# A change to a kernel

A Trainium2 kernel in raw Bass. Each change is traced through the code before it is run; then its result is given, and at the end why.

## The inputs

From the reference program:

~~~python
kernel_name = 'mk_lm_tower_d2_tok_ids512_r4_1322f5'
~~~

The reference program's inputs, by name, type and shape:

~~~text
x: int32 [64, 128]
L0_tok_token_table: float32 [15, 128]
L0_tok_pos_table: float32 [1024, 128]
L0_tok_row_table: float32 [30, 64]
L0_tok_col_table: float32 [30, 64]
L0_tok_w_spatial: float32 [128, 128]
L0_tok_ln_gamma: float32 [128]
L0_tok_ln_beta: float32 [128]
L0_attn_Wq: float32 [128, 1024]
L0_attn_bq: float32 [1024]
L0_attn_Wk: float32 [128, 1024]
L0_attn_bk: float32 [1024]
L0_attn_Wv: float32 [128, 1024]
L0_attn_bv: float32 [1024]
L0_attn_Wp: float32 [1024, 128]
L0_attn_bp: float32 [128]
L0_ffn_router_w: float32 [11, 128]
L0_ffn_W1: float32 [6, 128, 341]
L0_ffn_b1: float32 [6, 341]
L0_ffn_W2: float32 [6, 341, 128]
L0_ffn_b2: float32 [6, 128]
L1_attn_input_proj: float32 [128, 1024]
L1_attn_output_proj: float32 [1024, 128]
L1_attn_a_log: float32 [16]
L1_attn_b_proj: float32 [1024, 16]
L1_attn_c_proj: float32 [1024, 16]
L1_attn_dt_proj: float32 [1024]
L1_attn_skip_proj: float32 [1024]
L1_attn_amplitudes_real: float32 [2]
L1_attn_amplitudes_imag: float32 [2]
L1_attn_rotation_angles: float32 [2, 2]
L1_attn_walk_hamiltonian: float32 [2, 2]
L1_ffn_ln1_g: float32 [128]
L1_ffn_ln1_b: float32 [128]
L1_ffn_ln2_g: float32 [128]
L1_ffn_ln2_b: float32 [128]
L1_ffn_wq: float32 [128, 128]
L1_ffn_bq: float32 [128]
L1_ffn_wk: float32 [128, 128]
L1_ffn_bk: float32 [128]
L1_ffn_wv: float32 [128, 128]
L1_ffn_bv: float32 [128]
L1_ffn_wo: float32 [128, 128]
L1_ffn_bo: float32 [128]
L1_ffn_router_w: float32 [128, 8]
L1_ffn_router_b: float32 [8]
L1_ffn_w1: float32 [8, 128, 512]
L1_ffn_b1: float32 [8, 512]
L1_ffn_w2: float32 [8, 512, 128]
L1_ffn_b2: float32 [8, 128]
~~~

## The kernel

This version passes the check below. Parts that the changes do not touch are left out, as marked.

~~~python
import math
from contextlib import ExitStack
import numpy as np
import concourse.bass as bass
from concourse import mybir
F32 = mybir.dt.float32
I32 = mybir.dt.int32
ALU = mybir.AluOpType
ACT = mybir.ActivationFunctionType
X = mybir.AxisListType.X
P = 128
LN_EPS = 1e-5
# ... lines 13 to 15 left out
HEADS = 8
# ... lines 17 to 19 left out
CHUNKS = -(-FFN_ROWS // P)
# ... lines 21 to 24 left out
DK = P // HEADS
MOE_E, MOE_F = 8, 512
MOE_C = MOE_F // P
TABLE_ROWS = 96
SCALE = 1.0 / math.sqrt(P)
# ... lines 30 to 38 left out
def constants(nb):
# ... lines 40 to 71 left out
    rows = np.zeros((P, CHUNKS * P))
# ... lines 73 to 84 left out
    where, at = {}, 0
# ... lines 86 to 89 left out
def wait(eng, sem, n, own=False):
    if isinstance(n, int):
        if n > 0:
            eng.wait_ge(sem, n)
        return
    value = eng.to_reg(n)
    if own:
        eng.wait_ge(sem, 1)
    eng.wait_ge(sem, value)
def at(start, n=1):
    return bass.ds(start, n)
def build(nc, io, out, nb, where):
# ... lines 102 to 106 left out
    sorted_x = nc.dram_tensor("sorted_x", (sorted_rows, P + 1), F32).ap()
    with ExitStack() as ctx:
        def sb(name, shape, dt=F32):
            return ctx.enter_context(nc.sbuf_tensor(name, shape, dt))
        def sem(name):
            return ctx.enter_context(nc.semaphore(name))
        bank = [ctx.enter_context(nc.psum_tensor(f"bank{k}", [P, 512], F32)) for k in range(8)]
        A, B, C, D, E = bank[0:2], bank[2:4], bank[4:6], bank[6], bank[7]
        con = sb("con", [P, n_const])
        def const(name, rows=P):
            a, w = where[name]
            return con[0:rows, a:a + w]
        ident = const("ident")
        H = sb("H", [P, nb, P])
        wide = sb("wide", [P, nb * (P + 1)])
        H2 = wide[:, 0:nb * P].rearrange("p (b d) -> p b d", d=P)
        named = wide[:].rearrange("p (b d) -> p b d", d=P + 1)
        neg_half = sb("neg_half", [P, 1])
        w1 = sb("w1", [P, MOE_E, MOE_F])
        w2 = sb("w2", [P, MOE_E, MOE_C, P])
        vec = sb("vec", [P, P])
        vecT = sb("vecT", [P, P])
# ... lines 129 to 143 stand in the diff
            taken[0] += n
            assert taken[0] <= 420
            return small[:, taken[0] - n:taken[0]]
        arena = sb("arena", [P, 12544])
        used = [0]
        def room(*shape):
            n = int(np.prod(shape))
            a = arena[:, used[0]:used[0] + n]
            used[0] += n
            assert used[0] <= 12544, used[0]
            if len(shape) == 2:
                return a.rearrange("p (a b) -> p a b", a=shape[0])
            if len(shape) == 3:
                return a.rearrange("p (a b c) -> p a b c", a=shape[0], b=shape[1])
            return a
# ... lines 159 to 168 left out
        mx, negm, rsum, rinv = piece(HEADS), piece(HEADS), piece(HEADS), piece(HEADS)
        st1, mv1, ve1, rs1 = piece(6), piece(2), piece(1), piece(1)
        st2, mv2, ve2, rs2, nb2 = piece(6), piece(2), piece(1), piece(1), piece(1)
        st3, mv3, ve3 = piece(6), piece(2), piece(1)
# ... lines 173 to 183 left out
        con_in, ids_in, proj_in, table_in, rows_in = (
            sem("con_in"), sem("ids_in"), sem("proj_in"), sem("table_in"), sem("rows_in"))
        wp_in, moe_in, ffn_in = sem("wp_in"), sem("moe_in"), sem("ffn_in")
        ids_out = sem("ids_out")
        zeroed, ids_ready, ids_placed = sem("zeroed"), sem("ids_ready"), sem("ids_placed")
        a_prep_pe, a_prep_dve, a_prep_act = sem("a_prep_pe"), sem("a_prep_dve"), sem("a_prep_act")
        bc_done, oh_ready, em_done, em_evac = (
            sem("bc_done"), sem("oh_ready"), sem("em_done"), sem("em_evac"))
        mv1_ready, rs1_ready, t1_ready, h_ready = (
            sem("mv1_ready"), sem("rs1_ready"), sem("t1_ready"), sem("h_ready"))
        mv2_ready, rs2_ready, xs_ready = sem("mv2_ready"), sem("rs2_ready"), sem("xs_ready")
        g_done, g_evac = sem("g_done"), sem("g_evac")
        xw_done, xw_evac = sem("xw_done"), sem("xw_evac")
        gw_done, gw_evac = sem("gw_done"), sem("gw_evac")
        u_done, u_evac = sem("u_done"), sem("u_evac")
        s_done, negmax, exp_done, p_ready = (
            sem("s_done"), sem("negmax"), sem("exp_done"), sem("p_ready"))
        pt_done, pt_evac = sem("pt_done"), sem("pt_evac")
        o_done, o_added, bp_added, mv3_ready, rs3_ready = (
            sem("o_done"), sem("o_added"), sem("bp_added"), sem("mv3_ready"), sem("rs3_ready"))
        vec_zero, vec_in, late_in = sem("vec_zero"), sem("vec_in"), sem("late_in")
        spin_ready, waves_ready = sem("spin_ready"), sem("waves_ready")
        xn_ready, tb_done, xt_evac = sem("xn_ready"), sem("tb_done"), sem("xt_evac")
        rt_pe, rt_dve, rt_act = sem("rt_pe"), sem("rt_dve"), sem("rt_act")
        up_done, gelu_done, hw_ready, down_done = (
            sem("up_done"), sem("gelu_done"), sem("hw_ready"), sem("down_done"))
        ot_ready, ott_done, ffn_added, mvs_ready, rs4_ready = (
            sem("ot_ready"), sem("ott_done"), sem("ffn_added"), sem("mvs_ready"), sem("rs4_ready"))
# ... lines 212 to 220 stand in the diff
        e_dve, e_pe, e_act = sem("e_dve"), sem("e_pe"), sem("e_act")
        empty_ready, emptied, scattered = sem("empty_ready"), sem("emptied"), sem("scattered")
        f_in = [sem(f"f_in{k}") for k in range(4)]
        f_out = [sem(f"f_out{k}") for k in range(4)]
        f_t, f_xt, f_w, f_u, f_g, f_d, f_y = (sem(f"f_{n}") for n in ("t", "xt", "w", "u", "g", "d", "y"))
        phase_done = [sem(f"phase_{c}_done") for c in "ABCDE"]
        stored = sem("stored")
        def half(t, h):
            return t.rearrange("p h d -> p (h d)")[:, 512 * h:512 * h + 512]
        def heads4(b, n=P):
            return b[:, 0:4 * n].rearrange("p (h d) -> p h d", h=4)
        def on(b):
            return not isinstance(b, int) or 0 <= b < nb
        def upto(n, most=nb):
            return min(n, most) if isinstance(n, int) else n
# ... lines 236 to 276 left out
        aq, ak, av, ao = room(P), room(P), room(P), room(P)
        router_w, router_b = room(MOE_E), room(MOE_E)
        used[0] = 0
        logits = room(nb, MOE_E)
        km, pts2 = room(HEADS, P), room(HEADS, P)
# ... lines 282 to 292 stand in the diff
        probs, count, cmp = room(nb, MOE_E), room(nb, MOE_E), room(nb, MOE_E)
        chosen, kept, final = room(nb, MOE_E), room(nb, MOE_E), room(nb, MOE_E)
        total, running, rank = room(nb, MOE_E), room(nb, MOE_E), room(nb, MOE_E)
        best, slot, total_p, dropped = room(nb), room(nb), room(nb), room(nb)
        slot_i = room(nb).bitcast(I32)
        by_tile = room(tiles, MOE_E)
        tile_e = room(tiles)
        table_i = room(tiles).bitcast(I32)
        filled, ends, starts, base = piece(8), piece(8), piece(8), piece(8)
        tile_x, tile_y = room(4, P + 1), room(4, P)
        tile_token = room(4).bitcast(I32)
# ... lines 304 to 309 left out
        def run_groups(eng, body, last, peeled=2):
# ... lines 311 to 336 left out
        def ontile(t):
            return not isinstance(t, int) or 0 <= t < tiles
        @block.sync
        def _(sp):
            sp.dma_start(grid[0].bitcast(I32)[:, 0:P], io["x"]).then_inc(ids_in, 16)
            sp.dma_start(con[:], io["constants"]).then_inc(con_in, 16)
            for k, n in enumerate("qkv"):
                sp.dma_start(raw[k].rearrange("p h d -> p (h d)"), io[f"L0_attn_W{n}"]).then_inc(proj_in, 16)
                sp.dma_start(raw_bias[k:k + 1, :], io[f"L0_attn_b{n}"].unsqueeze(0)).then_inc(proj_in, 16)
            for dst, n in ((amp[:, 0:2], "amplitudes_real"), (amp[:, 2:4], "amplitudes_imag"), (a_log, "a_log")):
                sp.dma_start(dst, io["L1_attn_" + n].partition_broadcast(P)).then_inc(late_in, 16)
            for dst, n in ((rot, "rotation_angles"), (walk, "walk_hamiltonian")):
                sp.dma_start(dst, io["L1_attn_" + n].rearrange("a b -> (a b)").partition_broadcast(P)).then_inc(late_in, 16)
            sp.wait_ge(zeroed, 2)
            sp.dma_start(table[0:VOCAB, :], io["L0_tok_token_table"]).then_inc(table_in, 16)
# ... lines 352 to 359 stand in the diff
            for r, a in ((0, io["L1_attn_dt_proj"].rearrange("(c p) -> c p", p=P)),
                         (8, io["L1_attn_skip_proj"].rearrange("(c p) -> c p", p=P)),
# ... lines 362 to 368 stand in the diff
            for k in range(3):
                sp.dma_start(ids_rows[k], grid[k][:, 0:P]).then_inc(ids_out, 16)
            sp.wait_ge(ids_out, 48)
            sp.dma_start(idrow[0:3, :, :], ids_rows).then_inc(ids_placed, 16)
            sp.dma_start(f1[:, 0:FFN_ROWS].rearrange("p (e f) -> p e f", e=FFN_E),
                         io["L0_ffn_W1"].rearrange("e d f -> d e f")).then_inc(ffn_in, 16)
            w2_rows = io["L0_ffn_W2"].rearrange("e f d -> (e f) d")
            sp.dma_start(f2[:, 0:15, :], w2_rows[0:15 * P, :].rearrange("(c p) d -> p c d", p=P)).then_inc(ffn_in, 16)
            sp.dma_start(f2[0:FFN_ROWS - 15 * P, 15, :], w2_rows[15 * P:FFN_ROWS, :]).then_inc(ffn_in, 16)
            sp.dma_start(fb2[:], io["L0_ffn_b2"]).then_inc(ffn_in, 16)
            sp.dma_start(w1[:], io["L1_ffn_w1"].rearrange("e d f -> d e f")).then_inc(moe_in, 16)
            sp.dma_start(w2[:], io["L1_ffn_w2"].rearrange("e (c f) d -> f e c d", c=MOE_C)).then_inc(moe_in, 16)
            sp.dma_start(b2[:], io["L1_ffn_b2"].rearrange("e d -> (e d)").partition_broadcast(P)
                         .rearrange("p (e d) -> p e d", e=MOE_E)).then_inc(moe_in, 16)
            sp.wait_ge(phase_done[0], 4)
            sp.dma_start(ip_raw, io["L1_attn_input_proj"].rearrange("d (c p) -> d c p", p=P)).then_inc(late_in, 16)
            sp.dma_start(op_raw, io["L1_attn_output_proj"].rearrange("(c p) d -> p c d", p=P)).then_inc(late_in, 16)
            sp.dma_start(bproj, io["L1_attn_b_proj"].rearrange("(c p) n -> p c n", p=P)).then_inc(late_in, 16)
            sp.dma_start(cproj, io["L1_attn_c_proj"].rearrange("(c p) n -> p c n", p=P)).then_inc(late_in, 16)
            sp.wait_ge(empty_ready, 1)
            sp.dma_start(sorted_x.rearrange("(p c) d -> p c d", p=P),
                         empty.unsqueeze(1).broadcast_to([P, tiles, P + 1])).then_inc(emptied, 16)
            sp.wait_ge(phase_done[1], 4)
            for dst, n in ((aq, "wq"), (ak, "wk"), (av, "wv"), (ao, "wo"), (router_w, "router_w")):
                sp.dma_start(dst, io["L1_ffn_" + n]).then_inc(dw_in, 16)
            sp.dma_start(router_b, io["L1_ffn_router_b"].partition_broadcast(P)).then_inc(dw_in, 16)
            with sp.Fori(0, groups) as g:
                sp.wait_ge(d_hadd, 4 * g + 4)
                sp.dma_start(out[at(4 * g, 4), :, :].rearrange("b t d -> t b d"),
                             H[:, at(4 * g, 4), :]).then_inc(stored, 16)
# ... lines 399 to 414 stand in the diff
            pool.drain().then_inc(empty_ready, 1)
            pool.memset(f1[:, FFN_ROWS:CHUNKS * P], 0.0)
            pool.memset(f2[:, 15, :], 0.0)
# ... lines 418 to 424 stand in the diff
                return pool.tensor_tensor(out, ve, neg_half[:], ALU.pow)
            def step(j, par):
                if on(j + 3):
                    wait(pool, t1_ready, j + 4)
                    pool.tensor_tensor(t2, t1, gamma, ALU.mult)
                    pool.drain()
                    pool.tensor_tensor(H[:, at(j + 3), :], t2.unsqueeze(1), beta.unsqueeze(1), ALU.add).then_inc(h_ready, 1)
# ... lines 432 to 435 left out
                if on(j + 2):
                    wait(pool, xs_ready, j + 2, own=True)
# ... lines 438 to 443 left out
                if on(j + 4):
                    wait(pool, mv1_ready, j + 5, own=True)
                    rsqrt(rs1, ve1, mv1).then_inc(rs1_ready, 1)
                if on(j - 2):
                    wait(pool, mv3_ready, j - 1, own=True)
# ... lines 449 to 452 left out
                    pool.tensor_tensor(mrstd[:, at(j - 2)], mv3[:, 0:1], rstd[:, at(j - 2)], ALU.mult).then_inc(rs3_ready, 1)
# ... lines 454 to 456 left out
            def group(g, par):
                if ongroup(g - 1):
                    wait(pool, mvs_ready, g, own=True)
                    pool.tensor_scalar(ve4, mv4[:, :, 1], LN_EPS, None, ALU.add)
                    pool.drain()
                    pool.tensor_tensor(rstd[:, at(4 * g - 4, 4)], ve4, neg_half[:].broadcast_to([P, 4]), ALU.pow)
# ... lines 463 to 465 left out
            run_groups(pool, group, groups + 1)
            finish(pool, 1)
            enter(pool, 2)
            finish(pool, 2)
            enter(pool, 3)
# ... lines 471 to 515 stand in the diff
            pool.wait_ge(emptied, 16)
            for b in range(nb):
                pool.indirect_dma_start(sorted_x, bass.IndirectOffsetOnAxis(ap=slot_i[:, b:b + 1], axis=0), named[:, b, :],
                                        None, bounds_check=sorted_rows - 1, oob_is_err=False).then_inc(scattered, 16)
            finish(pool, 4)
            pool.wait_ge(stored, 16 * groups)
            def tile(i, k):
                t = 4 * i + k
                if ontile(t - 1):
                    n = (k - 1) % 4
                    wait(pool, f_y, t, own=True)
                    pool.indirect_dma_start(out.rearrange("b t d -> (b t) d"),
                                            bass.IndirectOffsetOnAxis(ap=tile_token[:, n:n + 1], axis=0), tile_y[:, n, :], None,
                                            bounds_check=tokens - 1, oob_is_err=False,
                                            compute_op=ALU.add).then_inc(f_out[n], 16)
            run_tiles(pool, tile)
            for n in range(4):
                pool.wait_ge(f_out[n], 16 * len(range(n, tiles, 4)))
# ... lines 534 to 678 left out
        def router0(dve):
            lg, pr, sel = pl[0:nb, 0:11], pl[0:nb, 11:22], pl[0:nb, 22:33]
# ... lines 681 to 762 left out
        def _(dve):
# ... lines 764 to 803 left out
            for h in range(2):
                last = dve.tensor_copy(wq[:, :, 64 * h:64 * h + 64].rearrange("p h e -> p e h"),
                                       A[h][:].rearrange("p (e h) -> p e h", h=HEADS))
            dve.wait_ge(a_prep_pe, 4)
            dve.tensor_copy(vecT[:], D[:, 256:384])
            dve.tensor_copy(gs, D[:, 0:P])
            dve.tensor_copy(t2[:, 0:TABLE_ROWS], D[:, P:P + TABLE_ROWS])
            dve.drain().then_inc(a_prep_dve, 1)
            dve.wait_ge(a_prep_pe, 5)
            dve.wait_ge(table_in, 64)
# ... lines 814 to 820 stand in the diff
                return dve.bn_aggr(mv, st)
            def step(j, par):
                if on(j):
                    for h in range(2):
                        m = slice(4 * h, 4 * h + 4)
                        wait(dve, s_done, 2 * j + h + 1)
                        dve.tensor_reduce(mx[:, m], heads4(C[h]), X, ALU.max)
                        dve.drain()
                        wait(dve, exp_done, 2 * j + h - 1)
                        dve.tensor_scalar(negm[:, m], mx[:, m], -SCALE, None, ALU.mult).then_inc(negmax, 1)
                if on(j + 5):
                    wait(dve, bc_done, j + 6)
                    wait(dve, em_done, j + 4)
                    dve.tensor_scalar(onehot[0:TABLE_ROWS, (par + 1) % 2, :], D[0:TABLE_ROWS, P:2 * P],
                                      const("key", TABLE_ROWS), None, ALU.is_equal).then_inc(oh_ready, 1)
                if on(j + 3):
                    wait(dve, rs1_ready, j + 4)
                    wait(dve, h_ready, j + 3)
                    dve.tensor_scalar(t1, t0, mv1[:, 0:1], rs1, ALU.subtract, ALU.mult).then_inc(t1_ready, 1)
# ... lines 840 to 843 left out
                if on(j + 1):
                    wait(dve, g_done, j + 2)
                    wait(dve, gw_done, 2 * j + 2)
                    dve.tensor_copy(gs, D[:, 0:P]).then_inc(g_evac, 1)
                if on(j + 2):
                    wait(dve, rs2_ready, j + 2, own=True)
                    wait(dve, h_ready, j + 3)
                    stats(st2, mv2, H[:, at(j + 2), :]).then_inc(mv2_ready, 1)
# ... lines 852 to 902 left out
            def group(g, par):
                for c in range(CHUNKS):
# ... lines 905 to 911 left out
                    if c == 8 and ongroup(g - 1):
                        wait(dve, ott_done, g)
                        rows = group_rows(H, g - 1)
# ... lines 915 to 923 left out
                if ongroup(g):
                    wait(dve, ott_done, g)
                    wait(dve, down_done, 16 * g + 16)
                    dve.tensor_tensor(ot, D[:].rearrange("p (b d) -> p b d", b=4),
                                      b2w[:, at(4 * g, 4)].unsqueeze(2).broadcast_to([P, 4, P]), ALU.add).then_inc(ot_ready, 1)
# ... lines 929 to 932 left out
            def states(g, par):
                if ongroup(g):
                    normalize(g, par, cxn, ct_done).then_inc(cxn_ready, 1)
                if ongroup(g - 1):
                    wait(dve, cz_done, g)
                    z = (B, C)[(par + 1) % 2]
                    for k in range(2):
                        rows = H[:, at(4 * g - 4 + 2 * k, 2), :]
# ... lines 941 to 948 left out
            for h in range(2):
                dve.wait_ge(c_pe, 7 + h)
                dve.tensor_copy(hb[:, :, 8 * h:8 * h + 8].rearrange("p b n -> p n b"), B[h][:, 0:nh].rearrange("p (n b) -> p n b", b=nb))
            dve.drain().then_inc(c_dve, 1)
            for q in range(nb // 8):
                for h in range(2):
                    dve.wait_ge(c_pe, 10 + 2 * q + h)
                    rows = H[:, 8 * q + 4 * h:8 * q + 4 * h + 4, :]
                    dve.tensor_tensor(rows, rows, (A, B)[q % 2][h][:].rearrange("p (b d) -> p b d", b=4), ALU.add).then_inc(c_added, 1)
# ... lines 958 to 1010 stand in the diff
                    dve.reciprocal(rctx.unsqueeze(2), c4[:, :, DK:DK + 1])
                    dve.drain()
                    wait(dve, d_t3, j + 3)
                    dve.tensor_tensor(ctxs.rearrange("p (h n) -> p h n", h=HEADS), c4[:, :, 0:DK],
                                      rctx.unsqueeze(2).broadcast_to([P, HEADS, DK]), ALU.mult).then_inc(d_ctx, 1)
            run_steps(dve, attend, **D_STEPS)
            finish(dve, 3)
            enter(dve, 4)
            routing(dve)
            finish(dve, 4)
            def tile(i, k):
                t = 4 * i + k
                if ontile(t + 1):
                    n = (k + 1) % 2
                    e = dve.value_load(table_i[0:1, at(t + 1)], min_val=0, max_val=MOE_E - 1)
# ... lines 1026 to 1038 stand in the diff
            run_tiles(dve, tile)
        @block.scalar
        def _(act):
            act.wait_ge(spin_ready, 1)
            act.activation(waves, spin, ACT.Sin).then_inc(waves_ready, 1)
            for k, (w, src) in enumerate(((wk, B), (wv, C))):
# ... lines 1045 to 1050 left out
            def step(j, par):
                if on(j - 1):
                    wait(act, o_done, j - 1)
                    for h in range(2):
                        wait(act, pt_done, 2 * j + h - 1)
                        act.activation(half(pts, h), B[h][:], ACT.Copy).then_inc(pt_evac, 1)
                if on(j):
                    wait(act, p_ready, 2 * j)
                    for h in range(2):
                        wait(act, negmax, 2 * j + h + 1)
                        for k in range(4):
                            c = 4 * h + k
                            last = act.activation(prob[:, c, :], C[h][:, k * P:k * P + P], ACT.Exp, bias=negm[:, c:c + 1],
                                                  scale=SCALE, accum_out=rsum[:, c:c + 1])
                        last.then_inc(exp_done, 1)
                if on(j + 1):
                    wait(act, s_done, 2 * j + 2)
                    for h in range(2):
                        wait(act, gw_done, 2 * j + h + 3)
                        act.activation(half(gws, h), B[h][:], ACT.Copy).then_inc(gw_evac, 1)
# ... lines 1071 to 1080 left out
            def group(g, par):
                for c in range(CHUNKS):
# ... lines 1083 to 1085 left out
                    act.activation(hid[:, c % 4].rearrange("p b d -> p (b d)"), ring[c % 4][:], ACT.Gelu,
                                   bias=fb1[:, c:c + 1]).then_inc(gelu_done, 1)
# ... lines 1088 to 1103 left out
            def states(g, par):
                if ongroup(g):
                    wait(act, cz_done, g - 1)
                    wait(act, ct_done, g + 1)
                    act.activation(cxt[:, par].rearrange("p b d -> p (b d)"), A[par][:], ACT.Copy).then_inc(cxt_evac, 1)
                if ongroup(g - 1):
                    wait(act, c_added, g, own=True)
# ... lines 1111 to 1123 left out
            act.preload_act_table(ACT.Exp)
            def attend(j, par):
                def exponentials(h):
                    wait(act, d_neg, 2 * j + h + 1)
                    for k in range(4):
                        c = 4 * h + k
# ... lines 1130 to 1149 stand in the diff
                    wait(act, d_wl, j - 3)
                    parts = [k for k, o in enumerate((2, -3, -6)) if on(j + o)]
                    a, b = min(parts), max(parts) + 1
                    if b - a != len(parts):
                        for k in parts:
                            act.activation(turned[:, k, :], A[0][:, k * P:k * P + P], ACT.Copy)
                    else:
                        act.activation(turned[:, a:b, :].rearrange("p a b -> p (a b)"), A[0][:, a * P:b * P], ACT.Copy)
# ... lines 1158 to 1173 stand in the diff
                if ontile(t + 1):
                    wait(act, f_u, t)
                    wait(act, f_t, t + 2)
                    act.activation(tile_xT[:, (k + 1) % 2, :], A[(k + 1) % 2][:, 0:P], ACT.Copy).then_inc(f_xt, 1)
                if ontile(t):
                    wait(act, f_d, t - 1)
                    wait(act, f_u, t + 1)
                    for c in range(MOE_C):
                        last = act.activation(tile_h[:, k % 2, c, :], B[k % 2][:, c * P:c * P + P], ACT.Gelu,
                                              bias=tile_b1[:, k % 2, c:c + 1])
# ... lines 1184 to 1186 left out
        def _(pe):
            pe.wait_ge(con_in, 16)
            pe.wait_ge(proj_in, 96)
            for r, dst in enumerate((A, B, C)):
                for h in range(2):
                    pe.matmul(dst[h][:], const("centre"), half(raw[r], h), start=True, stop=False)
                    last = pe.matmul(dst[h][:], const("bias_pick", 3)[:, r * P:(r + 1) * P], raw_bias[0:3, 512 * h:512 * h + 512],
                                     start=False, stop=True)
# ... lines 1195 to 1201 stand in the diff
            pe.matmul(E[0:TABLE_ROWS, 0:P], t2[:, 0:TABLE_ROWS], gs, start=True, stop=True).then_inc(a_prep_pe, 1)
            pe.wait_ge(a_prep_dve, 2)
            pe.wait_ge(a_prep_act, 1)
            pe.wait_ge(wp_in, 16)
            pe.wait_ge(ids_placed, 16)
            def step(j, par):
# ... lines 1208 to 1215 left out
                if on(j + 5):
                    wait(pe, oh_ready, j + 5)
                    wait(pe, g_evac, upto(j + 1))
                    pe.matmul(D[0:TABLE_ROWS, P:2 * P], const("spread", 3), idrow[0:3, at(j + 5), :],
                              start=True, stop=True).then_inc(bc_done, 1)
                if on(j - 1):
                    wait(pe, em_evac, upto(j + 4))
# ... lines 1223 to 1228 left out
                if on(j + 1):
                    wait(pe, oh_ready, upto(j + 6))
                    wait(pe, xs_ready, j + 2)
                    pe.matmul(D[:, 0:P], xs, xs, start=True, stop=True).then_inc(g_done, 1)
                    for h in range(2):
                        wait(pe, u_evac, 2 * j + h + 1)
                        pe.matmul(A[h][:], xs, half(wp, h), start=True, stop=True).then_inc(xw_done, 1)
# ... lines 1236 to 1353 left out
            for q in range(nb // 8):
                for h in range(2):
                    if q >= 2:
                        pe.wait_ge(c_added, groups + 2 * (q - 2) + h + 1)
                    pe.matmul((A, B)[q % 2][h][:], hT[:, q, :], back8.rearrange("p b d -> p (b d)")[:, 512 * h:512 * h + 512],
                              start=True, stop=True).then_inc(c_pe, 1)
            finish(pe, 2)
# ... lines 1361 to 1382 stand in the diff
                    wait(pe, d_lg, j - 7)
                    if on(j - 4):
                        pe.matmul(E[:, 0:P], ident, ctx_bias, start=True, stop=False)
                        last = pe.matmul(E[:, 0:P], turned[:, 1, :], ao, start=False, stop=True)
                    if on(j - 7):
                        last = pe.matmul(E[:, P:P + MOE_E], turned[:, 2, :], router_w, start=True, stop=True)
# ... lines 1389 to 1395 stand in the diff
                    last.then_inc(d_t3, 1)
                if on(j - 2):
                    wait(pe, d_ctx, j - 2)
                    wait(pe, d_pts, 2 * j - 2)
                    for h in range(HEADS):
                        last = pe.matmul(D[:, h * (DK + 1):(h + 1) * (DK + 1)], pts2[:, h, :], vals[:, (par - 2) % 4, h, :],
                                         start=True, stop=True)
                    last.then_inc(d_pv, 1)
                if on(j - 1):
                    for h in range(2):
                        wait(pe, d_pts, 2 * j + h - 3)
                        wait(pe, d_exp, 2 * j + h - 1)
                        for k in range(4):
                            last = pe.transpose(B[h][:, k * P:k * P + P], prob2[:, (par + 1) % 2, 4 * h + k, :], ident)
                        last.then_inc(d_pt, 1)
# ... lines 1411 to 1414 left out
            for src, banks, ready in ((chosen, A, 2), (final, B, 3)):
                pe.wait_ge(e_dve, ready)
                flat = src.rearrange("p b e -> p (b e)")
                pe.matmul(banks[0][:, 0:n8], const("before"), flat, start=True, stop=True)
                pe.matmul(banks[1][:, 0:n8], const("ones"), flat, start=True, stop=True).then_inc(e_pe, 1)
            pe.wait_ge(moe_in, 48)
            enter(pe, 5)
            def tile(i, k):
                t = 4 * i + k
                if ontile(t + 1):
                    n = (k + 1) % 4
                    wait(pe, f_xt, t)
                    wait(pe, f_in[n], 16 * (i + (k + 1) // 4) + 16)
                    pe.transpose(A[n % 2][:, 0:P], tile_x[:, n, 0:P], ident).then_inc(f_t, 1)
# ... lines 1429 to 1455 left out
def kernel(**inputs):
    import concourse.bacc as bacc
    from concourse.bass_utils import run_bass_kernel_spmd
    nb = inputs["x"].shape[0]
    blob, where = constants(nb)
    nc = bacc.Bacc("TRN2", target_bir_lowering=False, num_devices=1)
    arrays, io = {}, {}
    for name in INPUTS + ["constants"]:
        a = blob if name == "constants" else np.ascontiguousarray(inputs[name])
        arrays[f"in_{name}"] = a
        io[name] = nc.dram_tensor(f"in_{name}", a.shape, mybir.dt.from_np(a.dtype), kind="ExternalInput").ap()
# ... lines 1467 to 1470 left out
~~~

## The check

Each version is built for the chip and then run in the instruction-level simulator with its race detector on. The run must end, and the outputs must be finite and agree with the reference within bounds. A version can fail by a data race, a semaphore race, a deadlock, NaN or inf, wrong values, a read of memory that it has not written, or a refusal by the build. The simulator fills memory that was never written with NaN and refuses most reads of bytes that still belong to an earlier tile.

## Change 1, to the kernel above

~~~diff
--- before.py
+++ after.py
@@ -129,15 +129,16 @@
         empty = sb("empty", [P, P + 1])[:]
         dt_col, skip_col = vecT[:, 0:8], vecT[:, 8:16]
         b1, fb1 = vecT[:, 16:48], vecT[:, 48:64]
-        part_w, bq_col, bk_col, bv_col = vecT[:, 64:75], vecT[:, 75:76], vecT[:, 76:77], vecT[:, 77:78]
+        part_w, qkv_b = vecT[:, 64:75], vecT[:, 75:78]
+        bq_col, bk_col, bv_col = vecT[:, 75:76], vecT[:, 76:77], vecT[:, 77:78]
+        g1_col, be1_col, g2_col, be2_col = (vecT[:, k:k + 1] for k in range(78, 82))
         b2 = sb("b2", [P, MOE_E, P])
         f1 = sb("f1", [P, CHUNKS * P])
         f2 = sb("f2", [P, CHUNKS, P])
         fb2 = sb("fb2", [FFN_E, P])
-        rowsP = sb("rowsP", [P, 11, P])
-        gamma, beta, bp, g1, be1, g2, be2, bo, ctx_bias = (rowsP[:, k, :] for k in range(9))
-        pos = rowsP[:, 9, :]
-        table = rowsP[0:TABLE_ROWS, 10, :]
+        rowsP = sb("rowsP", [P, 7, P])
+        gamma, beta, bp, bo, ctx_bias, pos = (rowsP[:, k, :] for k in range(6))
+        table = rowsP[0:TABLE_ROWS, 6, :]
         small = sb("small", [P, 420])
         taken = [0]
         def piece(n):
@@ -212,9 +213,9 @@
         cxn_ready, ct_done, cxt_evac, cz_done, cz_evac, c_added = (
             sem("cxn_ready"), sem("ct_done"), sem("cxt_evac"), sem("cz_done"), sem("cz_evac"), sem("c_added"))
         c_pe, c_dve, c_act = sem("c_pe"), sem("c_dve"), sem("c_act")
-        (d_mv1, d_rs1, d_n2, d_r, d_qkv, d_qv, d_km, d_pv, d_ctx, d_x2, d_lg, d_mv3, d_rs3, d_hadd, d_n3, d_h2,
-         d_h2c) = (sem(f"d_{n}") for n in ("mv1", "rs1", "n2", "r", "qkv", "qv", "km", "pv", "ctx", "x2", "lg",
-                                           "mv3", "rs3", "hadd", "n3", "h2", "h2c"))
+        (d_mv1, d_rs1, d_n2, d_qkv, d_qv, d_km0, d_km1, d_pv, d_ctx, d_x2, d_lg, d_mv3, d_rs3, d_hadd, d_n3) = (
+            sem(f"d_{n}") for n in ("mv1", "rs1", "n2", "qkv", "qv", "km0", "km1", "pv", "ctx", "x2", "lg", "mv3",
+                                    "rs3", "hadd", "n3"))
         d_s, d_neg, d_exp, d_pt, d_pts = (sem(f"d_{n}") for n in ("s", "neg", "exp", "pt", "pts"))
         d_t3, d_ts, d_wl = sem("d_t3"), sem("d_ts"), sem("d_wl")
         dw_in, d_prep_pe, d_prep_dve = sem("dw_in"), sem("d_prep_pe"), sem("d_prep_dve")
@@ -282,11 +283,10 @@
         prob2 = room(2, HEADS, P)
         vals = room(4, HEADS, DK + 1)
         turned = room(3, P)
-        qT, n2, r1, att_in, x2, n3, r2, h2, ctxs = (room(P) for _ in range(9))
-        bv_all = room(P)
+        qT, n2, x2, n3 = room(2, P), room(2, P), room(2, P), room(2, P)
+        kT, ctxs, bv_all, be2_all = (room(P) for _ in range(4))
         assert used[0] <= low_end + STATES * P
-        mva, mvc, rsa, rsb, mra, mrb, va, vb = (
-            piece(2), piece(2), piece(1), piece(1), piece(1), piece(1), piece(1), piece(1))
+        mva, mvc, va2, rs2x, mr2x = piece(2), piece(2), piece(2), piece(2), piece(2)
         rsc, mrc, vc, rctx = piece(1), piece(1), piece(1), piece(HEADS)
         sta, stc = piece(6), piece(6)
         used[0] = 512
@@ -352,8 +352,7 @@
             sp.dma_start(t1[32:32 + MAX_H, 0:64], io["L0_tok_row_table"]).then_inc(table_in, 16)
             sp.dma_start(t1[64:64 + MAX_W, 64:128], io["L0_tok_col_table"]).then_inc(table_in, 16)
             sp.dma_start(t0, io["L0_tok_w_spatial"]).then_inc(table_in, 16)
-            for k, n in enumerate(["L0_tok_ln_gamma", "L0_tok_ln_beta", "L0_attn_bp", "L1_ffn_ln1_g", "L1_ffn_ln1_b",
-                                   "L1_ffn_ln2_g", "L1_ffn_ln2_b", "L1_ffn_bo"]):
+            for k, n in enumerate(["L0_tok_ln_gamma", "L0_tok_ln_beta", "L0_attn_bp", "L1_ffn_bo"]):
                 sp.dma_start(rowsP[:, k, :], io[n].partition_broadcast(P)).then_inc(rows_in, 16)
             sp.dma_start(pos, io["L0_tok_pos_table"][0:P, :]).then_inc(rows_in, 16)
             sp.dma_start(wp, io["L0_attn_Wp"].rearrange("(h n) d -> n h d", h=HEADS)).then_inc(wp_in, 16)
@@ -362,7 +361,9 @@
                          (16, io["L1_ffn_b1"].rearrange("e (c p) -> (e c) p", p=P)),
                          (48, ffn_b1[0:15 * P].rearrange("(c p) -> c p", p=P)),
                          (64, io["L0_ffn_router_w"]), (75, io["L1_ffn_bq"].unsqueeze(0)),
-                         (76, io["L1_ffn_bk"].unsqueeze(0)), (77, io["L1_ffn_bv"].unsqueeze(0))):
+                         (76, io["L1_ffn_bk"].unsqueeze(0)), (77, io["L1_ffn_bv"].unsqueeze(0)),
+                         (78, io["L1_ffn_ln1_g"].unsqueeze(0)), (79, io["L1_ffn_ln1_b"].unsqueeze(0)),
+                         (80, io["L1_ffn_ln2_g"].unsqueeze(0)), (81, io["L1_ffn_ln2_b"].unsqueeze(0))):
                 sp.dma_start(vec[r:r + a.shape[0], :], a).then_inc(vec_in, 16)
             sp.dma_start(vec[63:64, 0:FFN_ROWS - 15 * P], ffn_b1[15 * P:FFN_ROWS].unsqueeze(0)).then_inc(vec_in, 16)
             sp.wait_ge(ids_ready, 1)
@@ -399,16 +400,17 @@
             sp.wait_ge(scattered, 16 * nb)
             def tile(i, k):
                 t = 4 * i + k
-                if ontile(t + 2):
-                    wait(sp, f_y, t - 1, own=True)
-                    n = (k + 2) % 4
-                    sp.dma_start(tile_x[:, n, :], sorted_x[at((t + 2) * P, P), :]).then_inc(f_in[n], 16)
+                if ontile(t + 3):
+                    wait(sp, f_t, t, own=True)
+                    wait(sp, f_w, t)
+                    n = (k + 3) % 4
+                    sp.dma_start(tile_x[:, n, :], sorted_x[at((t + 3) * P, P), :]).then_inc(f_in[n], 16)
             run_tiles(sp, tile)
             sp.wait_ge(stored, 16 * groups)
         @block.gpsimd
         def _(pool):
             pool.memset(t1, 0.0)
-            pool.memset(rowsP[0:P, 10, :], 0.0)
+            pool.memset(rowsP[:, 6, :], 0.0)
             pool.memset(vec[:], 0.0)
             pool.memset(empty[:, 0:P], 0.0)
             pool.memset(empty[:, P:P + 1].bitcast(I32), tokens)
@@ -418,7 +420,7 @@
             pool.drain().then_inc(zeroed, 2)
             pool.memset(neg_half[:], -0.5)
             pool.drain()
-            pool.wait_ge(rows_in, 9 * 16)
+            pool.wait_ge(rows_in, 5 * 16)
             def rsqrt(out, ve, mv):
                 pool.tensor_scalar(ve, mv[:, 1:2], LN_EPS, None, ALU.add)
                 pool.drain()
@@ -471,45 +473,31 @@
             pool.memset(vals[:, :, :, DK:DK + 1], 1.0)
             pool.drain()
             def attend(j, par):
-                if on(j + 3):
-                    wait(pool, d_n2, j + 4)
-                    pool.tensor_tensor(r1, n2, g1, ALU.mult)
-                    pool.drain()
-                    wait(pool, d_t3, j + 3)
-                    pool.tensor_tensor(att_in, r1, be1, ALU.add).then_inc(d_r, 1)
                 if on(j + 4):
                     wait(pool, d_n2, j + 4, own=True)
                     wait(pool, d_mv1, j + 5, own=True)
-                    rsqrt(rsa, va, mva)
+                    pool.tensor_scalar(va2[:, 0:1], mva[:, 1:2], LN_EPS, None, ALU.add)
+                    pool.tensor_scalar(va2[:, 1:2], mva[:, 1:2], 1 + LN_EPS, LN_EPS ** 2, ALU.mult, ALU.add)
                     pool.drain()
-                    pool.tensor_tensor(vb, rsa, rsa, ALU.mult)
-                    pool.tensor_tensor(mra, mva[:, 0:1], rsa, ALU.mult)
+                    pool.tensor_tensor(rs2x, va2, neg_half[:].broadcast_to([P, 2]), ALU.pow)
                     pool.drain()
-                    pool.tensor_tensor(vb, vb, mva[:, 1:2], ALU.mult)
-                    pool.drain()
-                    pool.tensor_scalar(vb, vb, LN_EPS, None, ALU.add)
-                    pool.drain()
-                    pool.tensor_tensor(rsb, vb, neg_half[:], ALU.pow)
-                    pool.drain()
-                    pool.tensor_tensor(mrb, mra, rsb, ALU.mult)
-                    pool.tensor_tensor(rsb, rsa, rsb, ALU.mult)
+                    pool.tensor_scalar(mr2x, rs2x, mva[:, 0:1], None, ALU.mult)
                     pool.drain().then_inc(d_rs1, 1)
-                if on(j - 5):
-                    wait(pool, d_n3, j - 4)
-                    pool.tensor_tensor(r2, n3, g2, ALU.mult)
-                    pool.drain()
-                    wait(pool, d_t3, upto(j + 3, nb + 8))
-                    wait(pool, d_h2c, j - 5)
-                    pool.tensor_tensor(h2, r2, be2, ALU.add).then_inc(d_h2, 1)
+                if on(j + 1):
+                    wait(pool, d_s, 2 * j + 2)
+                    wait(pool, d_qv, j + 2)
+                    pool.tensor_tensor(km[:, 4:8, :], kT.unsqueeze(1).broadcast_to([P, 4, P]),
+                                       const("head_of_row")[:, 4:8].unsqueeze(2).broadcast_to([P, 4, P]),
+                                       ALU.mult).then_inc(d_km1, 1)
                 if on(j - 4):
                     wait(pool, d_x2, j - 3)
                     rows = H[:, at(j - 4), :]
-                    pool.tensor_tensor(rows, rows, x2.unsqueeze(1), ALU.add).then_inc(d_hadd, 1)
+                    pool.tensor_tensor(rows, rows, x2[:, par % 2].unsqueeze(1), ALU.add).then_inc(d_hadd, 1)
                     wait(pool, d_n3, j - 4, own=True)
                     wait(pool, d_mv3, j - 3)
                     rsqrt(rsc, vc, mvc)
                     pool.drain()
-                    pool.tensor_tensor(mrc, mvc[:, 0:1], rsc, ALU.mult).then_inc(d_rs3, 1)
+                    pool.tensor_scalar(mrc, rsc, mvc[:, 0:1], -1.0, ALU.mult, ALU.mult).then_inc(d_rs3, 1)
             run_steps(pool, attend, **D_STEPS)
             finish(pool, 3)
             pool.wait_ge(e_dve, 4)
@@ -814,7 +802,7 @@
             dve.tensor_tensor(table, table, E[0:TABLE_ROWS, 0:P], ALU.add)
             dve.drain().then_inc(a_prep_dve, 1)
             dve.wait_ge(con_in, 16)
-            dve.wait_ge(rows_in, 9 * 16)
+            dve.wait_ge(rows_in, 5 * 16)
             def stats(st, mv, src):
                 dve.bn_stats(st, src)
                 dve.drain()
@@ -958,53 +946,62 @@
             finish(dve, 2)
             enter(dve, 3)
             dve.tensor_copy(named[:, :, P].bitcast(I32), const("token_number"))
+            dve.tensor_copy(be2_all, be2_col.broadcast_to([P, P]))
+            dve.drain().then_inc(d_prep_dve, 1)
+            dve.wait_ge(d_prep_pe, 1)
+            dve.tensor_tensor(qkv_b, qkv_b, D[:, 0:3], ALU.add)
+            dve.tensor_tensor(router_b, router_b, D[:, 8:16], ALU.add)
+            dve.tensor_tensor(b1, b1, D[:, 16:48], ALU.add)
+            for w, scale in ((aq, g1_col), (ak, g1_col), (av, g1_col), (router_w, g2_col)):
+                dve.tensor_scalar(w, w, scale, None, ALU.mult)
+            dve.drain()
             dve.tensor_copy(bv_all, bv_col.broadcast_to([P, P]))
             dve.drain().then_inc(d_prep_dve, 1)
-            dve.wait_ge(d_prep_pe, 1)
-            dve.tensor_tensor(ctx_bias, D[:, 0:P], bo, ALU.add)
-            dve.wait_ge(dw_in, 6 * 16)
+            dve.wait_ge(d_prep_pe, 2)
+            dve.tensor_tensor(ctx_bias, D[:, 64:64 + P], bo, ALU.add)
             dve.drain().then_inc(d_prep_dve, 1)
             def attend(j, par):
-                if on(j):
-                    for h in range(2):
-                        m = slice(4 * h, 4 * h + 4)
-                        wait(dve, d_s, 2 * j + h + 1)
-                        dve.tensor_reduce(mx[:, m], heads4(C[h]), X, ALU.max)
-                        dve.drain()
-                        wait(dve, d_exp, 2 * j + h - 1)
-                        dve.tensor_scalar(negm[:, m], mx[:, m], -DK ** -0.5, None, ALU.mult).then_inc(d_neg, 1)
+                def largest(h):
+                    m = slice(4 * h, 4 * h + 4)
+                    wait(dve, d_s, 2 * j + h + 1)
+                    dve.tensor_reduce(mx[:, m], heads4(C[h]), X, ALU.max)
+                    dve.drain()
+                    wait(dve, d_exp, 2 * j + h - 1)
+                    dve.tensor_scalar(negm[:, m], mx[:, m], -DK ** -0.5, None, ALU.mult).then_inc(d_neg, 1)
                 if on(j + 3):
                     wait(dve, d_rs1, j + 4)
-                    wait(dve, d_r, j + 3)
-                    dve.tensor_scalar(named[:, at(j + 3), 0:P], H[:, at(j + 3), :], rsa, mra, ALU.mult, ALU.subtract)
-                    dve.tensor_scalar(n2.unsqueeze(1), H[:, at(j + 3), :], rsb, mrb, ALU.mult, ALU.subtract)
+                    wait(dve, d_t3, j + 2)
+                    dve.tensor_scalar(n2[:, (par + 1) % 2].unsqueeze(1), H[:, at(j + 3), :], rs2x[:, 1:2], mr2x[:, 1:2],
+                                      ALU.mult, ALU.subtract)
+                    dve.tensor_scalar(named[:, at(j + 3), 0:P], H[:, at(j + 3), :], rs2x[:, 0:1], mr2x[:, 0:1],
+                                      ALU.mult, ALU.subtract)
                     dve.drain().then_inc(d_n2, 1)
                 if on(j + 4):
                     wait(dve, d_rs1, j + 4, own=True)
                     stats(sta, mva, H[:, at(j + 4), :]).then_inc(d_mv1, 1)
+                if on(j):
+                    largest(0)
                 if on(j + 1):
-                    wait(dve, d_s, 2 * j + 2)
-                    wait(dve, d_qkv, j + 2)
+                    wait(dve, d_s, 2 * j + 1)
                     wait(dve, d_qv, j + 2)
-                    dve.scalar_tensor_tensor(km, A[1][:, P:2 * P].unsqueeze(1).broadcast_to([P, HEADS, P]), bk_col,
-                                             const("head_of_row").unsqueeze(2).broadcast_to([P, HEADS, P]),
-                                             ALU.add, ALU.mult).then_inc(d_km, 1)
-                if on(j - 5):
-                    wait(dve, d_rs3, j - 4)
-                    wait(dve, d_h2, j - 5)
-                    dve.tensor_scalar(n3, x2, rsc, mrc, ALU.mult, ALU.subtract).then_inc(d_n3, 1)
+                    dve.tensor_tensor(km[:, 0:4, :], kT.unsqueeze(1).broadcast_to([P, 4, P]),
+                                      const("head_of_row")[:, 0:4].unsqueeze(2).broadcast_to([P, 4, P]),
+                                      ALU.mult).then_inc(d_km0, 1)
+                if on(j):
+                    largest(1)
                 if on(j - 7):
                     wait(dve, d_wl, j - 3)
                     dve.tensor_tensor(logits[:, at(j - 7), :], E[:, P:P + MOE_E].unsqueeze(1), router_b.unsqueeze(1),
                                       ALU.add).then_inc(d_lg, 1)
                 if on(j - 4):
                     wait(dve, d_wl, j - 3)
-                    wait(dve, d_n3, j - 4)
-                    wait(dve, d_hadd, j - 4)
-                    dve.tensor_tensor(x2.unsqueeze(1), E[:, 0:P].unsqueeze(1), named[:, at(j - 4), 0:P], ALU.add).then_inc(d_x2, 1)
+                    wait(dve, d_n3, j - 5)
+                    wait(dve, d_hadd, j - 5)
+                    dve.tensor_tensor(x2[:, par % 2].unsqueeze(1), E[:, 0:P].unsqueeze(1), named[:, at(j - 4), 0:P],
+                                      ALU.add).then_inc(d_x2, 1)
                     dve.drain()
                     wait(dve, d_rs3, j - 4, own=True)
-                    stats(stc, mvc, x2).then_inc(d_mv3, 1)
+                    stats(stc, mvc, x2[:, par % 2]).then_inc(d_mv3, 1)
                 if on(j - 2):
                     wait(dve, d_pv, j - 1)
                     c4 = D[:, 0:HEADS * (DK + 1)].rearrange("p (h n) -> p h n", h=HEADS)
@@ -1026,13 +1023,16 @@
                     wait(dve, f_g, t)
                     dve.tensor_copy(tile_w1[:, n, :].unsqueeze(1), w1[:, at(e), :])
                     dve.tensor_copy(tile_b1[:, n, :], b1[:, at(e * MOE_C, MOE_C)])
+                    m = (k + 1) % 4
+                    wait(dve, f_out[m], 16 * (i + (k + 1) // 4))
+                    wait(dve, f_in[m], 16 * (i + (k + 1) // 4) + 16)
+                    dve.tensor_copy(tile_token[:, m:m + 1], tile_x[:, m, P:P + 1].bitcast(I32))
                     dve.drain().then_inc(f_w, 1)
                 if ontile(t - 1):
                     e = dve.value_load(table_i[0:1, at(t - 1)], min_val=0, max_val=MOE_E - 1)
                     n = (k - 1) % 4
                     wait(dve, f_out[n], 16 * (i + (k - 1) // 4))
                     wait(dve, f_d, t)
-                    dve.tensor_copy(tile_token[:, n:n + 1], tile_x[:, n, P:P + 1].bitcast(I32))
                     dve.tensor_tensor(tile_y[:, n, :].unsqueeze(1), C[(k - 1) % 2][:, 0:P].unsqueeze(1), b2[:, at(e), :],
                                       ALU.add)
                     dve.drain().then_inc(f_y, 1)
@@ -1130,20 +1130,31 @@
                         last = act.activation(prob2[:, par % 2, c, :], C[h][:, k * P:k * P + P], ACT.Exp, bias=negm[:, c:c + 1],
                                               scale=DK ** -0.5)
                     last.then_inc(d_exp, 1)
-                if on(j - 6):
-                    wait(act, d_h2, j - 5, own=True)
-                    act.activation(named[:, at(j - 6), 0:P], h2.unsqueeze(1), ACT.Copy).then_inc(d_h2c, 1)
+                if on(j - 2):
+                    wait(act, d_pv, j - 2)
+                    for h in range(2):
+                        wait(act, d_pt, 2 * j + h - 3)
+                        act.activation(half(pts2, h), B[h][:], ACT.Copy).then_inc(d_pts, 1)
+                if on(j + 1):
+                    wait(act, d_s, 2 * j)
+                    wait(act, d_km0, j + 1)
+                    wait(act, d_km1, j + 1)
+                    wait(act, d_pv, j - 2)
+                    wait(act, d_qkv, j + 2)
+                    act.activation(kT, A[1][:, P:2 * P], ACT.Identity, bias=bk_col)
+                    act.activation(qT[:, (par + 1) % 2], A[1][:, 0:P], ACT.Identity, bias=bq_col)
+                    act.activation(vals[:, (par + 1) % 4, :, 0:DK], A[1][:, 2 * P:3 * P].rearrange("p (h n) -> p h n", h=HEADS),
+                                   ACT.Copy)
+                    act.drain().then_inc(d_qv, 1)
+                if on(j - 5):
+                    wait(act, d_t3, upto(j + 2, nb + 8), own=True)
+                    wait(act, d_rs3, j - 4, own=True)
+                    act.activation(n3[:, (par + 1) % 2], x2[:, (par - 1) % 2], ACT.Identity, bias=mrc, scale=rsc)
+                    act.activation(named[:, at(j - 5), 0:P], x2[:, (par - 1) % 2].unsqueeze(1), ACT.Identity, bias=mrc, scale=rsc)
+                    act.drain().then_inc(d_n3, 1)
                 if on(j):
                     wait(act, d_pt, 2 * j - 2)
                     exponentials(0)
-                if on(j + 1):
-                    wait(act, d_qkv, j + 2)
-                    wait(act, d_s, 2 * j + 2)
-                    wait(act, d_pv, j - 2)
-                    act.activation(qT, A[1][:, 0:P], ACT.Identity, bias=bq_col)
-                    act.activation(vals[:, (par + 1) % 4, :, 0:DK], A[1][:, 2 * P:3 * P].rearrange("p (h n) -> p h n", h=HEADS),
-                                   ACT.Copy)
-                    act.drain().then_inc(d_qv, 1)
                 if on(j + 2) or on(j - 3) or on(j - 6):
                     wait(act, d_t3, j + 3)
                     wait(act, d_qkv, upto(j + 2))
@@ -1158,16 +1169,13 @@
                     act.drain().then_inc(d_ts, 1)
                 if on(j):
                     exponentials(1)
-                if on(j - 1):
-                    wait(act, d_pv, j - 2)
-                    for h in range(2):
-                        wait(act, d_pt, 2 * j + h - 1)
-                        act.activation(half(pts2, h), B[h][:], ACT.Copy).then_inc(d_pts, 1)
             run_steps(act, attend, **D_STEPS)
             finish(act, 3)
             act.wait_ge(e_dve, 1)
             act.activation(probs, logits, ACT.Exp).then_inc(e_act, 1)
             act.preload_act_table(ACT.Gelu)
+            for e in range(MOE_E):
+                act.activation(w1[:, e, :], w1[:, e, :], ACT.Copy, scale=g2_col)
             finish(act, 4)
             def tile(i, k):
                 t = 4 * i + k
@@ -1195,7 +1203,7 @@
                 last.then_inc(a_prep_pe, 1)
             pe.wait_ge(table_in, 64)
             pe.transpose(D[:, 0:P], t0, ident)
-            pe.wait_ge(vec_in, 9 * 16)
+            pe.wait_ge(vec_in, 13 * 16)
             pe.transpose(D[:, 256:384], vec[:], ident)
             pe.transpose(D[:, P:P + TABLE_ROWS], t1[0:TABLE_ROWS, :], ident[0:TABLE_ROWS, 0:TABLE_ROWS]).then_inc(a_prep_pe, 1)
             pe.wait_ge(a_prep_dve, 1)
@@ -1361,22 +1369,31 @@
             enter(pe, 3)
             pe.wait_ge(dw_in, 6 * 16)
             pe.wait_ge(d_prep_dve, 1)
-            pe.matmul(D[:, 0:P], bv_all, ao, start=True, stop=True).then_inc(d_prep_pe, 1)
+            for k, w in enumerate((aq, ak, av)):
+                pe.matmul(D[:, k:k + 1], w, be1_col, start=True, stop=True)
+            pe.matmul(D[:, 8:8 + MOE_E], be2_all, router_w, start=True, stop=True)
+            pe.wait_ge(moe_in, 48)
+            for e in range(MOE_E):
+                for c in range(MOE_C):
+                    k = 16 + e * MOE_C + c
+                    last = pe.matmul(D[:, k:k + 1], w1[:, e, c * P:c * P + P], be2_col, start=True, stop=True)
+            last.then_inc(d_prep_pe, 1)
             pe.wait_ge(d_prep_dve, 2)
+            pe.matmul(D[:, 64:64 + P], bv_all, ao, start=True, stop=True).then_inc(d_prep_pe, 1)
+            pe.wait_ge(d_prep_dve, 3)
             def attend(j, par):
-                if on(j):
-                    wait(pe, d_qv, j + 1)
-                    wait(pe, d_km, j + 1)
-                    for h in range(2):
-                        wait(pe, d_exp, 2 * j + h - 1)
-                        pe.matmul(C[h][:], qT, half(km, h), start=True, stop=True).then_inc(d_s, 1)
                 if on(j + 1):
                     wait(pe, d_qv, j + 1)
-                    wait(pe, d_km, j + 1)
                     wait(pe, d_ts, j + 2)
                     pe.matmul(A[1][:, 0:P], aq, turned[:, 0, :], start=True, stop=True)
                     pe.matmul(A[1][:, P:2 * P], ak, turned[:, 0, :], start=True, stop=True)
                     pe.matmul(A[1][:, 2 * P:3 * P], turned[:, 0, :], av, start=True, stop=True).then_inc(d_qkv, 1)
+                if on(j):
+                    wait(pe, d_qv, j + 1)
+                    for h, ready in enumerate((d_km0, d_km1)):
+                        wait(pe, ready, j + 1)
+                        wait(pe, d_exp, 2 * j + h - 1)
+                        pe.matmul(C[h][:], qT[:, par % 2], half(km, h), start=True, stop=True).then_inc(d_s, 1)
                 if on(j - 4) or on(j - 7):
                     wait(pe, d_ts, j + 2)
                     wait(pe, d_x2, upto(j - 4))
@@ -1389,7 +1406,7 @@
                     last.then_inc(d_wl, 1)
                 if on(j + 2) or on(j - 3) or on(j - 6):
                     wait(pe, d_ts, j + 2)
-                    for k, (o, src, ready) in enumerate(((2, att_in, d_r), (-3, ctxs, d_ctx), (-6, h2, d_h2))):
+                    for k, (o, src, ready) in enumerate(((2, n2[:, par % 2], d_n2), (-3, ctxs, d_ctx), (-6, n3[:, par % 2], d_n3))):
                         if on(j + o):
                             wait(pe, ready, j + o + 1)
                             last = pe.transpose(A[0][:, k * P:k * P + P], src, ident)
~~~

### Trace

**Step 1, hunks in order.**
- `vecT` columns 75..81 get the names `qkv_b`, `g1_col`, `be1_col`, `g2_col` and `be2_col`. `rowsP` shrinks from 11 to 7 rows, with `pos` at 5 and `table` at 6.
- Semaphores: `d_r`, `d_h2`, `d_h2c` and `d_km` go; `d_km0` and `d_km1` come.
- Arena: `qT`, `n2`, `x2`, `n3` get two slots; `kT` and `be2_all` are added. The small pieces become `va2`, `rs2x`, `mr2x`.
- SP: four row loads move into `vec`; the tile prefetch moves from t+2 to t+3.
- Pool: `rows_in` 5*16, new rsqrt arithmetic, `km[:, 4:8]`, negated `mrc`.
- DVE: weights folded in the prologue, `largest(h)`, lower half of `km`. In the tile loop `tile_token` is copied one stage earlier.
- ACT: `kT` evacuation, normalization by `Identity`, and after the loop `w1` scaled in place by `g2_col`.
- PE: `vec_in` 13*16, bias matmuls into `D`, reordered steps.

**Step 2, load counts and names.** Rows: four names plus `pos` make 5 increments of 16. The `vec` loads gain four, so 9 becomes 13. The zeroing `rowsP[:, 6, :]` covers the new `table`. Rows 78..81 of `vec` transpose into columns 78..81. These agree.

**Step 3, is the folding algebra right?** With variance v, the second inverse deviation is 1/sqrt(v(1+eps)+eps²), which is what `1 + LN_EPS, LN_EPS ** 2` builds. For the biases, `pe.matmul(D[:, k:k + 1], w, be1_col)` gives w^T be1. The router term uses `be2_all` with equal columns, so each row of `D[:, 8:16]` holds be2^T router_w. The 32 columns 16..47 match `b1` in order e*4+c. Each matmul has start=True on its own columns; the Trainium skill's PSUM page says such a start clears bits in the bank, not data, and nothing here accumulates later. Scaling of `aq`, `ak`, `av`, `router_w` follows `dve.wait_ge(d_prep_pe, 1)`, after all matmuls that need the raw weights. `w1` must stay raw until then too, and it does, since ACT scales it after phase 3. The values are right.

**Step 4, attention slots, middle step j=10.** `n2` for block 13 goes to slot 1; its last reader is the transpose of block 11 at PE step 9, and `d_t3` counts j+3, so 12 after step 9. The wait is `d_t3, j + 2` = 12. `qT` for block 11 overwrites block 9's; `d_s` 20 closes it. `kT` for block 11 waits `d_km0` and `d_km1` of 11, meaning blocks 0..10 are multiplied. `km[:, 0:4]` waits `d_s` 21 and `km[:, 4:8]` waits 22, the two halves of block 10's scores. `x2` for block 6 lands in slot 0, last held by block 4; `d_n3` 5 and `d_hadd` 5 cover both readers on other engines. `n3` for block 5 uses slot 1, last read by block 3's transpose at PE step 9; `d_t3` 12 covers it. `rsc` and `mrc` for block 6 wait `d_n3` 6, which is incremented after the drain of ACT's block 5. No gap remains here.

**Step 5, does the reorder form a cycle?** In step 10 PE first issues qkv for block 11, from `d_qv` 11 and `d_ts` 12, both from ACT step 9. ACT step 10 copies `pts2` (block 8: `d_pt` 17, 18, from PE step 9), then evacuates `d_qkv` 12, before its exponentials. DVE does `largest(0)` on `d_s` 21, then km0 on `d_qv` 12, then `largest(1)` on `d_s` 22. PE scores wait for km, `d_qv` 11 and `d_exp` 19 and 20, all from step 9. PE's transposes of block 9 need `d_pts` 17 and 18, given early in ACT step 10. Each wait points back to an earlier item. At the start, block 0's counts of zero or less are skipped.

**Step 6, tile loop, t=4 (i=1, k=0).** SP loads tile 7 into slot 3, held by tile 3. It waits `f_t` 4 and `f_w` 4: tile 3 transposed and its token copied. DVE copies tile 5's token into slot 1 after `f_out[1]` 16 (tile 1 scattered) and `f_in[1]` 32. Both agree. Whether `run_tiles` begins at t=-3 or earlier lies in omitted lines; the `(k + 1) // 4` forms with i=-1 suggest trips from t=-4.

**Step 7, the in-place write of `w1`.** ACT runs `act.activation(probs, logits, ACT.Exp).then_inc(e_act, 1)`, then the preload, then eight `act.activation(w1[:, e, :], w1[:, e, :], ACT.Copy, scale=g2_col)`, then `finish(act, 4)`. None of the eight increments anything. Who reads `w1` next? DVE, in `dve.tensor_copy(tile_w1[:, n, :].unsqueeze(1), w1[:, at(e), :])`. What orders it?
- `routing(dve)` can wait on `e_act`, but that is incremented before the scaling.
- After it stand `finish(dve, 4)`, `def tile` and `run_tiles(dve, tile)`. No `enter(dve, 5)` is printed between them, whereas PE has `enter(pe, 5)`.
- In the first trip, t=-1, the copy's guard is `wait(dve, f_g, t)`, which is -1 and skipped. At t=0 it is 0 and skipped too. Only t=1, waiting `f_g` 1, reaches past ACT's first Gelu and hence past the scaling.
- The new `f_in[m]` wait stands after the copy, and its chain runs SP, `scattered`, pool, `e_dve`; ACT's scaling is not in it.

So the copies of tiles 0 and 1 read an expert's rows that ACT writes with no order. The long routing probably puts the scaling first in time, but the engines share only semaphores, so nothing guarantees it. Before the change `w1` had no writer there.

**Step 8, could an unseen line order it?** The bodies of `finish`, `enter` and `run_tiles` are left out. `sp.wait_ge(phase_done[0], 4)` and paired finish/enter calls suggest that `finish` increments and `enter` waits. PE's separate `enter(pe, 5)` suggests that `run_tiles` does not enter.

**Step 9, space.** The arena gains two rooms of P against the assertion on `low_end + STATES * P`, whose terms are left out; `rowsP` shrinks. The small pieces total ten words before and ten after.

**Step 10, weighing.** The attention rewrite and the folding hold. The fault met first is the unordered pair on `w1`: ACT's scaling against DVE's first two tile copies. A race detector should report it even where timing makes the values right. The remaining doubts are the hidden helper bodies and the arena assertion.

Verdict before the run: it fails with a data race (chance of passing: 22 in 100).

### Result

The version failed with a data race.

~~~text
RaceCondition: Single-core race (core 0)
READ(w1) without proper synchronization with prior op WRITE(w1) which is Activation instruction #2151, but this READ is only synchronized with Activation instructions through #2150.
Prior Instruction I-6676 : ACT Activation out=[dt.float32@w1_set:[[4096, 128], [1, 512]]] in=[dt.float32@w1_set:[[4096, 128], [1, 512]], 0, dt.float32@vecT_set+80:[[128, 128], [1, 1]], 0] func=ActivationFunctionType.Copy 
Current Instruction I-4390 : DVE TensorCopy out=[dt.float32@arena_set+7438:[[12544, 128], [1, 512]]] in=[dt.float32@w1_set:R[DVE_tmp_4395][[4096, 128], [1, 512]]] 
~~~

## Trying a fix

Step 7 found it: I-6676, ACT #2151, is an in-place `w1` scaling, and I-4390 is the DVE copy into `tile_w1`. DVE is ordered only through #2150, before the scaling. A completion count after all eight scalings must reach DVE before `run_tiles`.

~~~diff
--- before.py
+++ after.py
@@ -1016,4 +1016,5 @@
             routing(dve)
             finish(dve, 4)
+            dve.wait_ge(e_act, 2)
             def tile(i, k):
                 t = 4 * i + k
@@ -1177,4 +1178,5 @@
             for e in range(MOE_E):
                 act.activation(w1[:, e, :], w1[:, e, :], ACT.Copy, scale=g2_col)
+            act.drain().then_inc(e_act, 1)
             finish(act, 4)
             def tile(i, k):
~~~

The drain increments `e_act` after all eight scalings, and DVE waits for 2 before any tile copy, so every read of `w1` follows its write. The new increment follows the Exp's on the same engine, so a wait for 1 stays safe. No cycle is seen, because ACT's scaling needs nothing from DVE's tile loop. The left-out uses of `e_act` and a fault later in the tile loop are the remaining risks. Chance of passing: 80 in 100.

The patched version passed the check.

The pass confirms the wait on `e_act`; the patched version was not run on a chip. The patch cures the fault; its wait covers all eight scalings, although a tile's copy reads one expert's rows. The forecast's "every read of `w1` follows its write" is too wide: PE's `w1[:, e, c * P:c * P + P]` matmuls read it raw beforehand. Nor must the count precede `run_tiles`; before the first `tile_w1` copy is enough.

## Why change 1 failed

An engine's write is ordered before another engine's read by an increment that shows the write complete and that the reader waits for, directly or through a chain of other engines' waits. Before the change no printed line wrote `w1` after its load by DMA.

A chip is exposed as well. The Trainium skill's architecture overview says that engines run in parallel and that unsynchronised access to one memory is a real hazard. DVE could copy unscaled weights.

The trace in hindsight. The cause was reached correctly. Step 7 decided it: it found the scalings without an increment, the Exp's increment placed before them, and `wait(dve, f_g, t)` skipped at t=-1 and t=0, and it showed that the new `f_in[m]` wait comes too late.

Step 8 rested on the left-out bodies of `finish`, `enter` and `run_tiles`. The message settles that doubt, since nothing in them ordered this read. The race was reported in the run, so the build had already got past step 9's arena assertion. The pass of the patched version bears out, in the simulator, the folding, the attention waits and the tile-loop waits in steps 3 to 6. It shows no second fault behind the first. It also bears out that a second increment of `e_act` does no harm: it is ordered after the Exp's increment on the same engine.

To carry over. When a change makes an engine rewrite in place a weight buffer that was only read before, find the first later read of the rewritten bytes by every other engine and require an order between them, such as a semaphore increment on the last write or on a drain after it, that the read waits for, directly or through a chain of waits. An increment just before the writes does not cover them, and a loop guard that is zero or less on the first trips orders nothing on those trips.
